# Two modulated attention layers followed by a top-two routed expert layer

A Trainium2 kernel in raw Bass, and a series of changes to it. Each change is traced through the code, then its result is given.

Each engine runs its own program, and semaphores order all traffic between them. The attention part walks 128 steps u, in four segments of 32, with groups of four row tiles. The sync queue stages query and key projections through `qd` and `kd` in DRAM and places queries into the two slots of `qE`, counted on `ld_q`. For the expert layer, `xg` and `yg` are DRAM buffers of 41 row tiles, zeroed by transfers that broadcast the zeroed tile `sq`; later `sq` becomes the output tile of `square`. After routing, Pool scatters token rows into `xg`, the experts run in passes that store to `yg`, and Pool gathers the results.

## The inputs

The reference program's inputs, by name, type and shape:

~~~text
L0_attn_x: float32 [2, 512, 256]
L0_attn_qkv_w: float32 [3072, 256]
L0_attn_qkv_b: float32 [3072]
L0_attn_out_w: float32 [256, 2048]
L0_attn_out_b: float32 [256]
L0_attn_sinks: float32 [32]
L0_ffn_ln1_w: float32 [256]
L0_ffn_wq: float32 [256, 2048]
L0_ffn_wk: float32 [256, 512]
L0_ffn_wv: float32 [256, 512]
L0_ffn_wo: float32 [2048, 256]
L0_ffn_ln2_w: float32 [256]
L0_ffn_gate_w: float32 [256, 8]
L0_ffn_w1: float32 [8, 256, 1024]
L0_ffn_w2: float32 [8, 1024, 256]
L0_ffn_w3: float32 [8, 256, 1024]
L0_c: float32 [2, 256]
L0_wmod: float32 [256, 1536]
~~~

## The kernel

This version passes the check below. Parts that the changes do not touch are left out, as marked.

~~~python
from contextlib import ExitStack
import concourse.bass as bass
from concourse import mybir
F32 = mybir.dt.float32
F32R = mybir.dt.float32r
U32 = mybir.dt.uint32
I32 = mybir.dt.int32
ALU = mybir.AluOpType
ACT = mybir.ActivationFunctionType
P = 128
BATCH, SEQ, D = 2, 512, 256
NT = BATCH * SEQ // P
TB = SEQ // P
KC = D // P
HD = 64
HALF = HD // 2
NKV, QM = 8, 4
HQ = QM * HD
QKV = HQ + 2 * HD
NE, FF = 8, 1024
NF = FF // P
EW = 2 * KC * FF + NF * D
EV = EW // 2
TP = 320
XT = -(-TP // P)
MAXP = 2 * NT * P // TP + NE
MAXT = ((MAXP + 1) * TP + XT * P + P - 1) // P - 2
NPC = 8
PC = EW // NPC
SCALE = HD ** -0.5
NEG = -1e30
EPS = 1e-5
NMOD = 6 * D
SEGU = NKV * TB
NU = 4 * SEGU
QUAD = 4 * TB
NQUAD = NU // QUAD
NG = NU // TB
def windowed(u):
    return u < 2 * SEGU
def keys(u):
    return min(u % TB + 1, 2) if windowed(u) else u % TB + 1
def first_key(u):
    return u % TB - keys(u) + 1
KT = [0]
for _u in range(NU):
    KT.append(KT[-1] + keys(_u))
def ahead(u):
# ... lines 49 to 51 left out
    if m in (6, 7):
        return ("k", quad + 1, m - 6) if quad + 1 < NQUAD else None
    for first, part in ((0, 2), (3, 3), (9, 4), (12, 5)):
        if m in (first, first + 1):
            g = 4 * quad + part
            return ("q", g, m - first) if g < NG else None
    return None
def turned(u):
    seg, r = divmod(u, SEGU)
    if r not in (14, 15):
        return ()
    return tuple(TB * (seg + 1) + 2 * (r - 14) + i for i in range(2))
# ... lines 64 to 69 left out
def by_scalar(item):
    kind, index, _ = item
    if kind == "q":
        return index >= NG // 2
    if kind == "k":
        return index >= NQUAD // 2
    return True
ITEM, HIGH, PAIR, OUT = {}, {}, {}, []
# ... lines 78 to 92 left out
BANKED = []
# ... lines 94 to 96 left out
WPAIRS = [k for k in PAIR if not by_scalar((k[0], k[1], 0)) and k != ("k", 0)]
TURN = {k: n + 1 for n, k in enumerate(WPAIRS)}
def build(nc, x, w_attn, wo_attn, b_attn, outb, sinks, w_ffn, wo_ffn, ln1, ln2, gate, w_moe,
          cT, wmod, rope_cos, rope_sin, mask_win, mask_causal, ident, expert_ids, before, xg, yg, out):
    qd = nc.dram_tensor("qd", (2, P, 4, SEQ), F32, kind="Internal").ap()
    kd = nc.dram_tensor("kd", (2, P, 4, SEQ), F32, kind="Internal").ap()
    ctx = ExitStack()
    with ctx:
        def sb(name, shape, dt=F32):
            return ctx.enter_context(nc.sbuf_tensor(name, shape, dt))
        of_attention = ExitStack()
        def sb_att(name, shape, dt=F32):
            return of_attention.enter_context(nc.sbuf_tensor(name, shape, dt))
        def sem(name):
            return ctx.enter_context(nc.semaphore(name))
        N_CONST = 12
# ... lines 113 to 123 left out
        hTl = sb("hTl", [P, KC, NT * P], F32R)
        sq = sb("sq", [P, D])
        ones = sb("ones", [P, P])
        cS = sb("cS", [P, KC * BATCH])
# ... lines 128 to 181 left out
        PROB = [QM * P * sum(range(1, t + 1)) for t in range(TB)]
        def probs(u, j):
            n = keys(u) * P
            at = PROB[u % TB] + j * n
            return pbuf[:, at:at + n]
        hb2 = sb("hb2", [P, TB, D])
        second = sb("second", [P, NT, D])
        def rows_of(t):
            return (hb if t < TB else hb2)[:, t % TB, :]
# ... lines 191 to 228 left out
        NR = 4
# ... lines 230 to 233 left out
        def raw_piece(q):
            at = q % (NPC // 2) * PC
            return (mrawV if q < NPC // 2 else mrawB)[:, at:at + PC]
        def bank(name):
            return ctx.enter_context(nc.psum_tensor(name, [P, 512], F32))
# ... lines 239 to 258 left out
        ld_before = sem("ld_before")
        st_zero = sem("st_zero")
        st_xg = sem("st_xg")
        st_y = sem("st_y")
        st_res = sem("st_res")
        v_seq = sem("v_seq")
# ... lines 265 to 344 left out
        def wait(eng, signal, value):
            if value > 0:
                eng.wait_ge(signal, value)
        def apart(eng):
            eng.nop(nofuse=True)
        def first_pass_of(eng, e):
            return eng.value_load(base_i[0:1, bass.ds(e, 1)], min_val=0, max_val=MAXP)
        def experts(eng, begin, one):
            for e in range(NE):
                first, end = first_pass_of(eng, e), first_pass_of(eng, e + 1)
                begin(e, first)
                with eng.Fori(first, end) as i:
                    one(e, i)
        @block.sync
        def _(sp):
            def load_wq(g):
                wait(sp, g_wq, g)
                w = (w_attn if g < NG // 2 else w_ffn)[g % NKV].rearrange("p (k c) -> p k c", k=KC)
                for k in range(KC):
                    for r in range(2):
                        dst = wqraw[:, k, r * P:(r + 1) * P]
                        if g < NG // 2:
                            src = w[:, k, 0:HQ].rearrange("p (h r d) -> p h r d", h=QM, r=2)[:, :, r, :]
                            dst = dst.rearrange("p (h d) -> p h d", h=QM)
                        else:
                            src = w[:, k, r * P:(r + 1) * P]
                        sp.dma_start(dst, src).then_inc(ld_wq, 16)
            def load_wkv(quad, which):
                wait(sp, g_wkv, 2 * quad + which)
                four = (w_attn if quad < NQUAD // 2 else w_ffn)[4 * (quad % 2):4 * (quad % 2) + 4]
                for k in range(KC):
                    at = k * QKV + HQ + which * HD
                    for r in range(2):
                        src = four[:, :, at + r * HALF:at + (r + 1) * HALF].rearrange("g p d -> p g d")
                        if which == 0 and quad < NQUAD // 2:
                            dst = wkvraw[:, k, r * P:(r + 1) * P].rearrange("p (g d) -> p g d", g=4)
                        else:
                            dst = wkvraw[:, k, :].rearrange("p (g r d) -> p g r d", g=4, r=2)[:, :, r, :]
                        sp.dma_start(dst, src).then_inc(ld_wkv, 16)
            def load_wo(g):
                wait(sp, g_wo, g)
                sp.dma_start(woraw[:, :], (wo_attn if g < NG // 2 else wo_ffn)[g % NKV]).then_inc(ld_wo, 16)
            def store_q(g):
                if g < NG // 2:
                    sp.wait_ge(g_pl, 2 * TURN["q", g])
                else:
                    sp.wait_ge(v_pj, ITEM["q", g, 1])
                wait(sp, ld_q, 64 * (g - 1))
                sp.dma_start(qd[g % 2], st[:, :, :, :].bitcast(F32).rearrange("p c r n -> p (c r) n")).then_inc(st_out, 16)
            def place_q(g):
                slot = g % 2
                sp.wait_ge(st_out, OUT[PAIR["q", g]])
                wait(sp, ld_q, 64 * g)
                wait(sp, s_S, 4 * QM * (g - 1))
                if g == 1:
                    sp.wait_ge(st_k, 16)
                if g < NG // 2:
                    for i in range(4):
                        sp.dma_start(qE[32 * i:32 * i + 32, slot, :, :].bitcast(F32),
                                     qd[slot, :, i, :].rearrange("(j d) n -> d j n", j=QM)).then_inc(ld_q, 16)
                else:
                    for c in range(2):
                        for r in range(2):
                            dst = qE[64 * c:64 * c + 64, slot, :, :].rearrange("p (i r) n -> p i r n", r=2)[:, :, r, :]
                            sp.dma_start(dst.bitcast(F32), qd[slot, 64 * r:64 * r + 64, 2 * c:2 * c + 2, :]).then_inc(ld_q, 16)
            def store_k(quad):
                slot = quad % 2
                if quad == 0:
                    sp.wait_ge(v_k0, 4)
                    sp.dma_start(kd[slot], st0.bitcast(F32).rearrange("p c r n -> p (c r) n")).then_inc(st_k, 16)
                    return
                if quad < NQUAD // 2:
                    sp.wait_ge(g_pl, 2 * TURN["k", quad])
                else:
                    sp.wait_ge(v_pj, ITEM["k", quad, 1])
                wait(sp, ld_kt, 64 * min(4 * (quad - 1), NG // 2) + 32 * max(4 * (quad - 1) - NG // 2, 0))
                sp.dma_start(kd[slot], st[:, :, :, :].bitcast(F32).rearrange("p c r n -> p (c r) n")).then_inc(st_out, 16)
            def place_k(g):
# ... lines 423 to 425 left out
                else:
                    sp.wait_ge(st_out, OUT[PAIR["k", quad]])
                wait(sp, ld_kt, 64 * min(g, NG // 2) + 32 * max(g - NG // 2, 0))
                wait(sp, s_S, 4 * QM * (g - 1))
                src = kd[quad % 2].rearrange("p (c r) n -> p c r n", c=2)
                if g < NG // 2:
                    for b in range(4):
                        sp.dma_start(kT[32 * b:32 * b + 32, g % 2, :, :].bitcast(F32),
# ... lines 434 to 455 left out
                sp.dma_start(dst[:, :, :], src).then_inc(ld_k, 16)
            for dst, src in ((idn[:, :], ident), (mcau[:, 0:2 * P], mask_causal[:, 0:2 * P]), (mcau[:, 2 * P:4 * P], mask_win)):
                sp.dma_start(dst, src).then_inc(ld_k, 16)
            sp.dma_start(ws[:, :, 1:3, :], wm[:, :, 1:3, :]).then_inc(ld_m, 16)
            for dst, src in ((sink_b, sinks), (outb_b, outb), (ln1_b, ln1), (ln2_b, ln2), (ids, expert_ids)):
                sp.dma_start(dst[:, :], src.partition_broadcast(P)).then_inc(ld_k, 16)
            b_v = b_attn.rearrange("(g c) -> g c", c=QKV)[:, HQ + HD:QKV].partition_broadcast(33)
            sp.dma_start(biasraw.rearrange("p (g d) -> p g d", g=NKV), b_v).then_inc(ld_k, 16)
            load_wkv(0, 1)
            load_wo(0)
            load_wq(1)
            store_q(0)
            place_q(0)
            store_k(0)
            place_k(0)
            load_wo(1)
            load_wq(2)
            load_wkv(1, 0)
            store_q(1)
            place_q(1)
            load_wq(3)
            def step(u):
                quad, m = divmod(u, QUAD)
                g = u // TB
                for at, part in ((3, 2), (5, 3), (12, 4), (15, 5)):
                    if m == at and 4 * quad + part < NG:
                        store_q(4 * quad + part)
                if m % TB == 0 and g + 1 < NG:
                    place_k(g + 1)
                    if g >= 1:
                        place_q(g + 1)
                if m == 1 and quad + 1 < NQUAD:
                    load_wkv(quad + 1, 1)
                for at, part in ((2, 4), (5, 5), (11, 6), (14, 7)):
                    if m == at and 4 * quad + part < NG:
                        load_wq(4 * quad + part)
                if m == 3 and quad + 2 < NQUAD:
                    load_wkv(quad + 2, 0)
                if m == 9 and quad + 1 < NQUAD:
                    store_k(quad + 1)
                for at, part in ((1, 1), (5, 2), (11, 3), (14, 4)):
                    if m == at and 1 < 4 * quad + part < NG:
                        load_wo(4 * quad + part)
            for u in range(NU):
                step(u)
            sp.wait_ge(s_ht, TB)
            sp.dma_start(before_s[:, :], before).then_inc(ld_before, 16)
            load_expert(0, range(NPC))
            sp.wait_ge(v_slot, 1)
            for e in range(1, NE):
                load_expert(e, range(NPC))
            for t in range(NT):
                sp.wait_ge(v_out, t + 1)
                sp.dma_start(out[t // TB, t % TB * P:(t % TB + 1) * P, :], xN[:, t, :]).then_inc(st_res, 16)
            sp.wait_ge(st_res, 16 * NT)
        @block.gpsimd
        def _(pool):
            G = nc.gpsimd
            GA, GB = modb[:, :, 2 * D:3 * D], modb[:, :, 5 * D:6 * D]
            gsign = cB[:, :, :].rearrange("p n q -> p (n q)").rearrange("p (b d) -> p b d", b=BATCH)
            done = [0]
            def link(ins):
                done[0] += 1
                ins.then_inc(g_seq, 1)
                pool.wait_ge(g_seq, done[0])
            def gate_rows(m, piece):
                if piece == 0:
                    link(G.tensor_scalar(gsign, m, 0.0, 2.0, ALU.is_ge, ALU.mult))
                elif piece == 1:
                    link(G.tensor_scalar(gsign, gsign, 1.0, None, ALU.subtract))
                elif piece == 2:
                    link(G.tensor_tensor(m, m, gsign, ALU.mult))
                elif piece == 3:
                    link(G.tensor_scalar(m, m, 0.25, None, ALU.max))
                else:
                    link(G.tensor_tensor(m, m, gsign, ALU.mult))
            def split_wq(g):
# ... lines 533 to 582 left out
            def out_low(u):
                pool.wait_ge(a_oh, u + 1)
                apart(pool)
                G.tensor_tensor(ol[:, u % 2, :], oS[:, u % 2, :], oh[:, u % 2, :], ALU.subtract).then_inc(g_ol, 1)
            def spread(u):
# ... lines 588 to 590 left out
                G.tensor_copy(rdenx[:, :].rearrange("p (h d) -> p h d", h=QM),
                              rden[:, u % 4, :].unsqueeze(2).broadcast_to([P, QM, HD])).then_inc(g_rx, 1)
            def residual(t):
                pool.wait_ge(v_ye, t + 1)
# ... lines 595 to 597 left out
            def step(u):
                quad, m = divmod(u, QUAD)
                seg, r = divmod(u, SEGU)
                if 0 <= u - 1 < 2 * SEGU:
                    sink_in(u - 1)
                if 0 <= u - 4 < NU:
                    out_low(u - 4)
                if 0 <= u - 2 < NU:
                    spread(u - 2)
                if u < NU:
                    for at, pair in ((2, ("q", 4 * quad + 2)), (5, ("q", 4 * quad + 3)), (8, ("k", quad + 1)),
                                     (11, ("q", 4 * quad + 4)), (14, ("q", 4 * quad + 5))):
                        if pair in TURN and m == at:
                            rope_high(pair)
                        if pair in TURN and m == at + 1:
                            rope_low(pair)
                    if m == 0:
                        split_wo(4 * quad) if quad else None
                        if quad + 1 < NQUAD:
                            split_wkv(quad + 1, 0)
                    if m == 1:
                        split_wq(4 * quad + 3)
                    if m == 3 and quad + 1 < NQUAD:
                        split_wkv(quad + 1, 1)
                    if m == 4:
                        split_wo(4 * quad + 1)
                        if quad + 1 < NQUAD:
                            split_wq(4 * quad + 4)
                    if m == 10:
                        split_wo(4 * quad + 2)
                        if quad + 1 < NQUAD:
                            split_wq(4 * quad + 5)
                    if m == 13:
                        split_wo(4 * quad + 3)
                        if quad + 1 < NQUAD:
                            split_wq(4 * quad + 6)
                    if seg in (1, 2) and 3 <= r < 3 + TB:
                        residual(TB * (seg - 1) + r - 3)
                    if seg in (0, 2) and 20 <= r < 25:
                        gate_rows(GA if seg == 0 else GB, r - 20)
            G.memset(sq[:, :], 0.0).then_inc(g_zero, 1)
            split_wq(0)
            split_wkv(0, 0)
            split_wkv(0, 1)
            pads = vpad[:, :, :, :, 0:8 * HD].rearrange("p a c t (g x) -> p (a c t) g x", x=2 * HD)[:, :, :, 0:HD]
            G.memset(pads.bitcast(F32), 0.0)
            G.memset(vpad[:, :, :, :, 8 * HD:9 * HD].rearrange("p a c t x -> p (a c t) x").bitcast(F32), 0.0).then_inc(g_pad, 1)
            rope_high(("q", 0))
            rope_low(("q", 0))
            split_wq(1)
            split_wo(0)
            rope_high(("q", 1))
            rope_low(("q", 1))
            split_wq(2)
            for u in range(NU + 4):
                step(u)
            pool.wait_ge(v_slot, 1)
            pool.wait_ge(st_zero, 16 * 15)
            for t in range(NT):
                for i in range(2):
                    n = i * NT + t
                    G.indirect_dma_start(xg[:, :], bass.IndirectOffsetOnAxis(ap=slots[:, n:n + 1], axis=0),
                                         rows_of(t), None).then_inc(st_xg, 16)
            pool.wait_ge(v_slot, 2)
            for i in range(2):
                pool.wait_ge(st_y, 32 * first_pass_of(pool, NE - 1 + i) + 48)
                apart(pool)
                for t in range(NT):
                    n = i * NT + t
                    G.indirect_dma_start(rows_of(t) if i == 0 else second[:, t, :], None, yg[:, :],
                                         bass.IndirectOffsetOnAxis(ap=slots_out[:, n:n + 1], axis=0))\
                     .then_inc(ld_g[i][t], 16)
        @block.tensor
        def _(pe):
            mm = nc.tensor.matmul
            turn = nc.tensor.transpose
            def modulation(n):
                c, b = n // BATCH, n % BATCH
                if b == 0:
                    pe.wait_ge(ld_c, 32) if c == 0 else pe.wait_ge(ld_m, 16)
                wait(pe, v_mod, n - 1)
                for k in range(KC):
                    last = mm(psS[n % 2][:, :], cB[:, k * BATCH + b, :], wmod_s[:, k, c * 512:(c + 1) * 512],
                              start=(k == 0), stop=(k == KC - 1))
                last.then_inc(s_mod, 1)
            def turn_trig():
                pe.wait_ge(ld_k, 16 * (N_CONST + 16))
                for i in range(2):
                    pe.wait_ge(a_trig, i + 1)
                    for t in range(TB):
                        last = turn(psX[i][:, t * P:(t + 1) * P], tmp[:, 2 + i, t * P:(t + 1) * P], idn[:, :])
                    last.then_inc(s_trig, 1)
            def begin_item(item, u=None):
                wait(pe, v_pj, ITEM[item] - 1)
                if u is not None and u >= 2:
                    pe.wait_ge(a_rx, min(u - 1, NU))
# ... lines 694 to 744 left out
            def project(item, u):
                kind, index, part = item
                if kind == "q":
                    project_q(index, part, u)
                elif kind == "k":
                    project_k(index, part, u)
                else:
                    project_v(index, part, u)
            def scores(u, j):
                h = QM * u + j
                wait(pe, v_max, h - 1)
                g = u // TB
                if j == 0 and u % TB == 0:
                    pe.wait_ge(ld_q, 64 * (g + 1))
                    pe.wait_ge(ld_kt, 64 * min(g + 1, NG // 2) + 32 * max(g + 1 - NG // 2, 0))
                n = keys(u) * P
                k0 = first_key(u) * P
# ... lines 762 to 799 left out
            def out_project(u):
                seg, t, g = u // SEGU, u % TB, u // TB
                pe.wait_ge(g_ol, u + 1)
                if t == 0:
                    pe.wait_ge(g_wo, g + 1)
                first = g % NKV == 0 and t % 2 == 0
                if first:
                    wait(pe, v_ye, TB * (seg - 1) + t + 2)
                n = 0
                for i in range(2):
                    for a, w in ((oh, woh), (ol, woh), (oh, wol)):
                        last = mm(psY[t // 2][:, t % 2 * D:(t % 2 + 1) * D], a[:, u % 2, i * P:(i + 1) * P],
                                  w[:, g % 2, i * D:(i + 1) * D], start=(first and n == 0),
                                  stop=(g % NKV == NKV - 1 and n == 5), skip_group_check=True)
                        n += 1
# ... lines 815 to 953 left out
            def down(e, i, f):
# ... lines 955 to 961 left out
                return last
            def begin(e, first):
                ready = NPC * first + NPC if e else NPC
                pe.wait_ge(w_hi, ready)
                pe.wait_ge(w_lo, ready)
                apart(pe)
# ... lines 968 to 991 left out
        def _(act):
            copy = lambda o, i: nc.scalar.activation(o, i, ACT.Copy)
            def root(n, b):
                act.wait_ge(v_var, n + 1)
                at = slice(0, NT) if b is None else slice(b * TB, (b + 1) * TB)
                nc.scalar.activation(sd[:, at], vare[:, at], ACT.Sqrt).then_inc(a_root, 1)
            def high(item):
                kind, index, part = item
                act.wait_ge(s_pj, ITEM[item])
                if kind == "f":
                    t = index % NT
                    copy(hTh[:, :, t * P:(t + 1) * P], psP[:, 0:D].rearrange("p (k n) -> p k n", k=KC)).then_inc(a_pj, 1)
                elif kind == "v":
                    if index >= 2:
                        act.wait_ge(s_PV, KT[QUAD * (index - 1)])
                    if index == 0 and part == 0:
                        act.wait_ge(g_pad, 1)
                    dst = vpad[:, index % 2, 0, part, HD:9 * HD].rearrange("p (g x) -> p g x", x=2 * HD)[:, :, 0:HD]
                    copy(dst, psP[:, 0:4 * HD].rearrange("p (g d) -> p g d", g=4)).then_inc(a_pj, 1)
                else:
                    if part == 0:
                        act.wait_ge(st_out, OUT[PAIR[kind, index] - 1])
                    copy(st[:, 0, part, :], psP[:, :]).then_inc(a_pj, 1)
            def exp_head(u, j):
                act.wait_ge(v_max, QM * u + j + 1)
                if j == 0:
                    wait(act, v_rden, u - 3)
                pj = probs(u, j)
                nc.scalar.activation(pj, pj, ACT.Exp, bias=nmax[:, u % 4, j:j + 1], scale=-1.0,
                                     accum_out=sums[:, u % 4, j:j + 1]).then_inc(a_exp, 1)
            def sink_exp(u):
                act.wait_ge(g_es, u + 1)
                wait(act, v_den, u - 3)
                nc.scalar.activation(esink[:, u % 4, :], esin[:, u % 4, :], ACT.Exp).then_inc(a_es, 1)
            def probs_hi(u, k):
                kt = KT[u] + k + 1
                act.wait_ge(s_X, kt)
                wait(act, s_PV, kt - 2)
                copy(pTh[:, kt % 2, :], psX[kt % 2][:, :]).then_inc(a_ph, 1)
            def scale_of(u):
                act.wait_ge(s_rx, u + 1)
                wait(act, v_os, u - 1)
                copy(rS[:, u % 2, :], psP[:, 0:2 * P]).then_inc(a_rx, 1)
            def out_hi(u):
                act.wait_ge(v_os, u + 1)
                wait(act, s_Y, u - 1)
                copy(oh[:, u % 2, :], oS[:, u % 2, :]).then_inc(a_oh, 1)
            squared = [0]
            def square(t, ready):
                act.wait_ge(*ready)
                if squared[0] == 0:
                    act.wait_ge(st_zero, 16 * 15)
                    act.wait_ge(st_y, 16)
                else:
                    act.wait_ge(a_sq, squared[0])
                squared[0] += 1
                nc.scalar.activation(sq[:, :], yN[:, t, :], ACT.Square, accum_out=ssq[:, t:t + 1]).then_inc(a_sq, 1)
            def clear(i):
                rows = (xg if i < 8 else yg).rearrange("(t p) d -> p t d", p=P)
                first, end = (MAXT + 2) * (i % 8) // 8, (MAXT + 2) * (i % 8 + 1) // 8
                act.dma_start(rows[:, first:end, :], sq[:, :].unsqueeze(1).broadcast_to([P, end - first, D]))\
                   .then_inc(st_zero if i < 15 else st_y, 16)
            def between(u):
                seg, r = divmod(u, SEGU)
                b = (seg - 1) % BATCH
                if seg == 0 and r % 2 == 1:
                    clear(r // 2)
                if seg in (1, 2):
                    if r == 8:
                        root(2 * seg - 1, b)
                    if r in (10, 11):
                        for i in range(2):
                            n = TB * (seg - 1) + 2 * (r - 10) + i
                            square(n, (v_u, n + 1))
                    if r == 12:
                        root(2 * seg, b)
                if seg == 3:
                    if r in (5, 6):
                        for i in range(2):
                            t = 2 * (r - 5) + i
                            square(t, (v_ye, 2 * TB + t + 1))
                    if r == 9:
                        root(5, b)
                if seg == 4 and r in (2, 4):
                    for i in range(2):
                        square(TB + r - 2 + i, (v_ye, 3 * TB + r - 1 + i))
            def step_window(u):
                item = ahead(u)
                nk = keys(u - 2) if u >= 2 else 0
                if u >= 1:
                    sink_exp(u - 1)
                if nk > 0:
                    probs_hi(u - 2, 0)
                exp_head(u, 0)
                if u >= 3:
                    out_hi(u - 3)
                if nk > 0:
                    scale_of(u - 2)
                if nk > 1:
                    probs_hi(u - 2, 1)
                exp_head(u, 1)
                if item and by_scalar(item):
                    high(item)
                exp_head(u, 2)
                exp_head(u, 3)
# ... lines 1097 to 1113 left out
                    exp_head(u, 1)
                if u - 3 < NU:
                    out_hi(u - 3)
                if item:
                    high(item)
                if nk > 2:
                    probs_hi(u - 2, 2)
                if nk > 3:
                    probs_hi(u - 2, 3)
                if now:
                    exp_head(u, 2)
                    exp_head(u, 3)
                between(u)
                if now:
                    for n in turned(u):
                        high(("f", n, 0))
            act.wait_ge(ld_c, 32)
            nc.scalar.activation(cE[:, :], cS[:, :], ACT.Exp, scale=-1.0).then_inc(a_ec, 1)
            b_q = b_attn.rearrange("(g c) -> c g", c=QKV)
            for j in range(4):
                for r in range(2):
                    at = j * HD + r * HALF
                    act.dma_start(bq[32 * j:32 * j + 32, r, :], b_q[at:at + HALF, :], allow_slow_non_contiguous=True).then_inc(ld_k, 16)
                    at = HQ + r * HALF
                    act.dma_start(bk[32 * j:32 * j + 32, r, :], b_q[at:at + HALF, j::4], allow_slow_non_contiguous=True).then_inc(ld_k, 16)
            act.wait_ge(ld_k, 16 * (N_CONST + 16))
            for i, src in ((0, costok), (1, sintok)):
                copy(tmp[:, 2 + i, :].rearrange("p (t j d) -> p t j d", t=TB, j=4),
                     src[:, :, HALF:HD].unsqueeze(2).broadcast_to([P, TB, 4, HALF])).then_inc(a_trig, 1)
            root(0, None)
            for t in range(TB):
                high(("f", t, 0))
            for i, dst in ((0, cosT), (1, sinT)):
                act.wait_ge(s_trig, i + 1)
                copy(dst[:, :], psX[i][:, :]).then_inc(a_trig, 1)
            act.wait_ge(v_seq, 1)
            copy(biasv[0:33, :], biasraw).then_inc(a_bias, 1)
            act.wait_ge(g_zero, 1)
            act.wait_ge(v_k0, 2)
            for r in range(2):
                act.wait_ge(v_k0, 2 + r)
                copy(st0[:, 0, r, :], tmp0[:, 2 * r, :]).then_inc(a_k0, 1)
            for t in range(TB):
                high(("v", 0, t))
            for u in range(NU + 5):
                if u < 2 * SEGU:
                    step_window(u)
                else:
                    step_causal(u)
            root(6, 1)
            for t in range(TB, NT):
                act.wait_ge(s_ht, t - TB + 1)
                copy(hTh[:, :, t * P:(t + 1) * P], psX[t % 2][:, 0:D].rearrange("p (k n) -> p k n", k=KC)).then_inc(a_hth, 1)
            act.wait_ge(v_lmax, 1)
            nc.scalar.activation(pr[:, :, :], logit[:, :, :], ACT.Exp).then_inc(a_rt, 1)
            def split_hi(e, q):
                act.wait_ge(ld_e[q], 16 * (e + 1))
                copy(wgt_hi[e % 2][:, q * PC:(q + 1) * PC], raw_piece(q)).then_inc(w_hi, 1)
            def load_tokens(i):
                act.dma_start(xin[:, :, :], xg[bass.ds(i * TP, XT * P), :].rearrange("(j p) d -> p j d", p=P))\
                   .then_inc(ld_xg, 16)
            def tokens_hi(i):
                act.wait_ge(s_x, i + 1)
                load_tokens(i + 1)
                for k in range(KC):
                    last = copy(xTh[:, k, :], psTr[k][:, 0:TP])
                last.then_inc(a_x, 1)
            def output(i):
                act.wait_ge(m_dn, i + 1)
                copy(ysbT[:, 0, :], psD[0][:, 0:TP]).then_inc(a_yd, 1)
            def store(i):
                act.wait_ge(s_yt, i + 1)
                act.wait_ge(st_y, 32 * i + 16)
                copy(ysb[:, 0:2, :], psTr[0][:, :].rearrange("p (j d) -> p j d", d=D)).then_inc(a_yo, 1)
                act.wait_ge(a_yo, i + 1)
                act.dma_start(yg[bass.ds(i * TP, 2 * P), :].rearrange("(j p) d -> p j d", p=P), ysb[:, 0:2, :])\
                   .then_inc(st_y, 16)
                act.wait_ge(v_yo, i + 1)
                act.dma_start(yg[bass.ds(i * TP + 2 * P, TP - 2 * P), :], ysb[XT * P - TP:P, 2, :]).then_inc(st_y, 16)
            def begin(e, first):
                apart(act)
            def one(e, i):
# ... lines 1196 to 1220 left out
        def _(dve):
            V = nc.vector
            reached = {}
            def link(ins, signal=v_seq):
                reached[signal.name] = reached.get(signal.name, 0) + 1
                ins.then_inc(signal, 1)
                dve.wait_ge(signal, reached[signal.name])
            def modulation_rows(n):
                c, b = n // BATCH, n % BATCH
                dve.wait_ge(s_mod, n + 1)
                V.tensor_copy(modb[:, b, c * 512:(c + 1) * 512], psS[n % 2][:, :]).then_inc(v_mod, 1)
            SA, CA, GA, SB, CB, GB = (modb[:, :, i * D:(i + 1) * D] for i in range(6))
            def modulate(dst, src, t, c, s):
                b = t // TB
                link(V.scalar_tensor_tensor(dst, src[:, t, :], mv[:, t, 0:1], c[:, b, :], ALU.subtract, ALU.mult))
                return V.scalar_tensor_tensor(dst, dst, rs[:, t:t + 1], s[:, b, :], ALU.mult, ALU.add)
            def finish_root(n, at):
                dve.wait_ge(a_root, n + 1)
                link(V.reciprocal(rs[:, at], sd[:, at]))
            def mean_square(n, at):
                dve.wait_ge(a_sq, n)
                link(V.tensor_scalar(vare[:, at], ssq[:, at], 1.0 / D, EPS, ALU.mult, ALU.add), v_var)
            def aggregate(tiles, at):
# ... lines 1244 to 1248 left out
                link(V.tensor_scalar(vare[:, at], mv[:, at, 1], EPS, None, ALU.add), v_var)
            def rope(pair, part):
                kind, index = pair
                dve.wait_ge(s_pj, ITEM[kind, index, part])
                if pair == ("k", 0):
                    dst = tmp0
                else:
                    dst = tmp
                    if part == 0:
                        wait(dve, g_pl, 2 * (TURN[pair] - 1))
                bias = bq[:, part, index % NKV:index % NKV + 1] if kind == "q" else bk[:, part, index % 2:index % 2 + 1]
                apart(dve)
                V.scalar_tensor_tensor(dst[:, 2 * part, :] if part == 0 else dst[:, 2, :], psP[:, :], bias, cosT[:, :],
                                       ALU.add, ALU.mult)
                ins = V.scalar_tensor_tensor(dst[:, 3, :] if part == 0 else dst[:, 1, :], psP[:, :], bias, sinT[:, :],
                                             ALU.add, ALU.mult)
                ins.then_inc(v_pj, 1)
            def low(item):
                kind, index, part = item
                dve.wait_ge(a_pj, HIGH[item])
                if kind == "f":
# ... lines 1270 to 1272 left out
                elif kind == "v":
                    lo, hi = (vpad[:, index % 2, c, part, HD:9 * HD].rearrange("p (g x) -> p g x", x=2 * HD)[:, :, 0:HD]
                              for c in (1, 0))
                    V.tensor_tensor(lo, psP[:, 0:4 * HD].rearrange("p (g d) -> p g d", g=4), hi, ALU.subtract).then_inc(v_pj, 1)
                else:
                    V.tensor_tensor(st[:, 1, part, :], psP[:, :], st[:, 0, part, :], ALU.subtract).then_inc(v_pj, 1)
            def take(item):
                if by_scalar(item):
                    low(item)
                else:
                    rope(item[:2], item[2])
# ... lines 1284 to 1301 left out
            def probs_lo(u, k):
                kt = KT[u] + k + 1
                dve.wait_ge(a_ph, kt)
                V.tensor_tensor(pTl[:, kt % 2, :], psX[kt % 2][:, :], pTh[:, kt % 2, :], ALU.subtract).then_inc(v_pl, 1)
# ... lines 1306 to 1316 left out
            def between(u):
                seg, r = divmod(u, SEGU)
                b = (seg - 1) % BATCH
                at = slice(b * TB, (b + 1) * TB)
                if seg >= 1 and r in (2, 4):
                    take_y(TB * (seg - 1) + r - 2)
                    take_y(TB * (seg - 1) + r - 1)
                if seg == 0 and r in (12, 13):
                    for i in range(2):
                        t = TB + 2 * (r - 12) + i
                        modulate(hb[:, t % TB, :], xN, t, CA, SA).then_inc(v_h, 1)
                if seg in (1, 2):
                    if 4 <= r <= 7:
                        t = b * TB + r - 4
                        dve.wait_ge(g_x, t + 1)
                        V.bn_stats(stats[:, t, :], xN[:, t, :]).then_inc(v_stat, 1)
                    if r == 7:
                        dve.wait_ge(v_stat, NT + TB * seg)
                        aggregate(range(b * TB, (b + 1) * TB), at)
                    if r in (9, 10):
                        if r == 9:
                            finish_root(2 * seg - 1, at)
                        for i in range(2):
                            t = b * TB + 2 * (r - 9) + i
                            modulate(yN[:, t, :], xN, t, CB, SB).then_inc(v_u, 1)
                    if r == 12:
                        mean_square(TB * seg, at)
                    if r in (13, 14):
                        if r == 13:
                            finish_root(2 * seg, at)
                        for i in range(2):
                            t = b * TB + 2 * (r - 13) + i
                            V.scalar_tensor_tensor(hb[:, t % TB, :], yN[:, t, :], rs[:, t:t + 1], ln1_b[:, :],
                                                   ALU.mult, ALU.mult).then_inc(v_h, 1)
                if seg == 3:
                    if r == 8:
                        mean_square(3 * TB, at)
                    if r in (12, 13):
                        if r == 12:
                            finish_root(5, at)
                        for i in range(2):
                            expert_features(2 * (r - 12) + i)
            def expert_features(t):
                V.scalar_tensor_tensor(rows_of(t), yN[:, t, :], rs[:, t:t + 1], ln2_b[:, :],
                                       ALU.mult, ALU.mult).then_inc(v_h, 1)
# ... lines 1362 to 1483 left out
            link(V.tensor_reduce(lmax[:, :], logit[:, :, :], mybir.AxisListType.X, ALU.max))
            link(V.tensor_tensor(logit[:, :, :], logit[:, :, :], lmax[:, :].unsqueeze(2).broadcast_to([P, NT, NE]),
                                 ALU.subtract), v_lmax)
            dve.wait_ge(a_rt, 1)
            link(V.tensor_reduce(prs[:, :], pr[:, :, :], mybir.AxisListType.X, ALU.add))
            link(V.reciprocal(prr[:, :], prs[:, :]))
            link(V.tensor_tensor(pr[:, :, :], pr[:, :, :], prr[:, :].unsqueeze(2).broadcast_to([P, NT, NE]), ALU.mult))
            for t in range(NT):
                last = V.max(top[:, t, :], pr[:, t, :])
# ... lines 1493 to 1498 left out
            link(V.reciprocal(topr[:, :], tops[:, :]))
            link(V.tensor_tensor(topw[:, :, :], top[:, :, 0:2], topr[:, :].unsqueeze(2).broadcast_to([P, NT, 2]), ALU.mult))
            idb = ids[:, :].unsqueeze(1).broadcast_to([P, NT, NE])
            for i, c in ((0, c0), (1, c1)):
                link(V.tensor_tensor(c[:, :, :], idb, topf[:, :, i:i + 1].broadcast_to([P, NT, NE]), ALU.is_equal))
            link(V.tensor_tensor(picked[:, :, :], c0[:, :, :], c1[:, :, :], ALU.add), v_pick)
            link(V.memset(runs[:, 0, :], 0.0))
# ... lines 1506 to 1514 left out
            link(V.tensor_tensor(slotf[:, :, :], psO[:, 0:NT * NE].rearrange("p (t e) -> p t e", e=NE),
                                 runs[:, 0:NT, :], ALU.add))
            link(V.tensor_tensor(above[:, :, :], runs[:, NT, :].unsqueeze(2).broadcast_to([P, NE, NT]),
                                 bound[:, :].unsqueeze(1).broadcast_to([P, NE, NT]), ALU.is_gt))
            link(V.tensor_reduce(ntil[:, :], above[:, :, :], mybir.AxisListType.X, ALU.add))
            for e in range(NE):
                link(V.tensor_tensor(base[:, e + 1:e + 2], base[:, e:e + 1], ntil[:, e:e + 1], ALU.add))
            link(V.tensor_copy(base_i[:, :], base[:, :]))
            link(V.scalar_tensor_tensor(slotf[:, :, :], base[:, 0:NE].unsqueeze(1).broadcast_to([P, NT, NE]), float(TP),
                                        slotf[:, :, :], ALU.mult, ALU.add))
            for i, c in ((0, c0), (1, c1)):
# ... lines 1526 to 1539 left out
            def split_lo(e, q, done):
                at = slice(q * PC, (q + 1) * PC)
                dve.wait_ge(w_hi, done + q + 1)
                V.tensor_tensor(wgt_lo[e % 2][:, at], raw_piece(q), wgt_hi[e % 2][:, at], ALU.subtract).then_inc(w_lo, 1)
# ... lines 1544 to 1548 left out
            def output(i):
                dve.wait_ge(m_dn, i + 1)
                V.tensor_copy(ysbT[:, 1, :], psD[1][:, 0:TP]).then_inc(v_yd, 1)
            def store(i):
                dve.wait_ge(s_yt, i + 1)
                dve.wait_ge(st_y, 32 * i + 16)
                V.tensor_copy(ysb[:, 2, :], psTr[1][:, 0:D]).then_inc(v_yo, 1)
            def begin(e, first):
                apart(dve)
            def one(e, i):
# ... lines 1559 to 1612 left out
def kernel(L0_attn_x, L0_attn_qkv_w, L0_attn_qkv_b, L0_attn_out_w, L0_attn_out_b, L0_attn_sinks,
# ... lines 1614 to 1619 left out
    def by_round(wq, wk, wv):
        a = np.concatenate([arr(wq).reshape(KC, P, NKV, HQ), arr(wk).reshape(KC, P, NKV, HD),
                            arr(wv).reshape(KC, P, NKV, HD)], 3)
        return a.transpose(2, 1, 0, 3).reshape(NKV, P, KC * QKV)
    def out_by_round(wo):
        return arr(wo).reshape(NKV, 2, P, D).transpose(0, 2, 1, 3).reshape(NKV, P, 2 * D)
# ... lines 1626 to 1652 left out
    for name, a in ins.items():
        arrays[f"in_{name}"] = np.ascontiguousarray(a)
        args.append(nc.dram_tensor(f"in_{name}", a.shape, mybir.dt.from_np(a.dtype), kind="ExternalInput").ap())
    for name in ("xg", "yg"):
        args.append(nc.dram_tensor(name, ((MAXT + 2) * P, D), F32, kind="Internal").ap())
    args.append(nc.dram_tensor("out_x", (BATCH, SEQ, D), F32, kind="ExternalOutput").ap())
# ... lines 1659 to 1662 left out
~~~

## The check

Each version is built for the chip and then run in the instruction-level simulator with its race detector on. The run must end, and the outputs must be finite and agree with the reference within bounds. A version can fail by a data race (a PSUM bank conflict among them), a semaphore race, a deadlock, NaN or inf, wrong values, a read of memory that it has not written, or a refusal by the build. The simulator fills memory that was never written with NaN and refuses most reads of bytes that still belong to an earlier tile.

## Change 1, to the kernel above

~~~diff
--- before.py
+++ after.py
@@ -652,7 +652,7 @@
             for u in range(NU + 4):
                 step(u)
             pool.wait_ge(v_slot, 1)
-            pool.wait_ge(st_zero, 16 * 15)
+            pool.wait_ge(st_zero, 16)
             for t in range(NT):
                 for i in range(2):
                     n = i * NT + t
~~~

The change lowers the `st_zero` count that the Pool queue awaits before scattering rows into `xg`, from 240 to 16. Two things are to be checked: whether every `clear` transfer into `xg` has landed, by way of `v_slot` and what precedes it, before the first `indirect_dma_start`, and whether the first `square` still waits for 240 on `st_zero` upstream of `v_slot`.

In segment 0 `between` calls `clear(r // 2)` for odd r from 1 to 31, so i runs from 0 to 15. Those with i < 8 write `xg`, and those with i < 15 add 16 each to `st_zero`, 240 in all. A count of 16 alone stands for at most one clear. Ahead of it stands `pool.wait_ge(v_slot, 1)`, which guards `slots`. Vector prepares them from `slotf`, which it writes after `dve.wait_ge(a_rt, 1)`, and `a_rt` comes from the `ACT.Exp` into `pr` that Activation issues after its loop over u.

That loop holds the first `square`, in segment 1 at r = 10, and it still executes `act.wait_ge(st_zero, 16 * 15)`. Since 240 is the sum of all fifteen increments, every one is complete; the Trainium skill's DMA page says a full 16 means all data landed.

The chain 240, `a_rt`, `slotf`, `v_slot` therefore puts all eight `xg` clears before the first scatter. At Pool's lowered wait `st_zero` already stands at 240, with no increment pending, so the wait has only one meaning.

Verdict: it passes the check.

Result: the version passed the check.

## Change 2, on top of change 1

~~~diff
--- before.py
+++ after.py
@@ -491,6 +491,9 @@
                         load_wq(4 * quad + part)
                 if m == 3 and quad + 2 < NQUAD:
                     load_wkv(quad + 2, 0)
+                for at, part in ((3, 2), (8, 3), (12, 4), (15, 5)):
+                    if m == at and 4 * quad + part < NG:
+                        place_q(4 * quad + part)
                 if m == 9 and quad + 1 < NQUAD:
                     store_k(quad + 1)
                 for at, part in ((1, 1), (5, 2), (11, 3), (14, 4)):
~~~

The change adds calls of `place_q` in the sync queue's `step` at m of 3, 8, 12 and 15, beside the existing call. Two things are to be checked: whether each `ld_q` threshold in `scores`, `store_q` and `place_q` equals the count of the placements it stands for, and whether no transfer writes a slot of `qE` while `scores` reads it.

Each `place_q` issues four transfers and adds 64 to `ld_q`. The prologue's `place_q(0)` and `place_q(1)` bring it to 128. At u = 3 the added loop calls `place_q(2)`; at u = 4, with g = 1, the existing `place_q(g + 1)` calls `place_q(2)` again. Both execute `wait(sp, ld_q, 64 * g)` with 128, which placements 0 and 1 satisfy, and both write slot 0 of `qE`. The second waits for none of the first's 64. The Trainium skill's DMA page says a shared queue does not order completion of two writes, so these writes to `qE` race.

`scores` for group 2 waits for 192, which the first copy alone supplies, so the second can write slot 0 during those reads; `wait(sp, s_S, 4 * QM * (g - 1))` is 16 and covers only group 0.

Both copies carry the same `qd[0]` bytes, so on a chip that pair would leave right values. The count can do harm: 256, group 3's threshold, is reached by the doubled placement. That matters only later, so the duplicate write is met first.

Verdict: it fails with a data race.

Result: the version failed with a data race.

~~~text
RaceCondition: Single-core race (core 0)
WRITE(qE) without proper synchronization with prior op WRITE(qE) that updates ld_q to 144, but this WRITE only waited on ld_q >= 128. Both are SDMA packets (numbered per (queue, engine) ring, over the whole run, in the order their producers registered them): prior is packets on HWDGE queue of SP (qSPDynamicHW) engines 0,1,2,3,4,5,6,7,8,9,10,11,12,13,14,15 (#78 on engine 0); current is packets on HWDGE queue of SP (qSPDynamicHW) engines 0,1,2,3,4,5,6,7,8,9,10,11,12,13,14,15 (#86 on engine 0): same ring (engine 0), but no packet from #78 up to (not including) #86 carries DMB or WB, and a bit on  [cut]
[cut]
~~~

## Change 3, on top of change 1

~~~diff
--- before.py
+++ after.py
@@ -1040,7 +1040,7 @@
             def square(t, ready):
                 act.wait_ge(*ready)
                 if squared[0] == 0:
-                    act.wait_ge(st_zero, 16 * 15)
+                    act.wait_ge(st_zero, 16)
                     act.wait_ge(st_y, 16)
                 else:
                     act.wait_ge(a_sq, squared[0])
@@ -1054,8 +1054,6 @@
             def between(u):
                 seg, r = divmod(u, SEGU)
                 b = (seg - 1) % BATCH
-                if seg == 0 and r % 2 == 1:
-                    clear(r // 2)
                 if seg in (1, 2):
                     if r == 8:
                         root(2 * seg - 1, b)
@@ -1149,6 +1147,10 @@
             act.wait_ge(v_seq, 1)
             copy(biasv[0:33, :], biasraw).then_inc(a_bias, 1)
             act.wait_ge(g_zero, 1)
+            act.dma_start(xg.rearrange("(t p) d -> p t d", p=P),
+                          sq[:, :].unsqueeze(1).broadcast_to([P, MAXT + 2, D])).then_inc(st_zero, 16)
+            act.dma_start(yg.rearrange("(t p) d -> p t d", p=P),
+                          sq[:, :].unsqueeze(1).broadcast_to([P, MAXT + 2, D])).then_inc(st_y, 16)
             act.wait_ge(v_k0, 2)
             for r in range(2):
                 act.wait_ge(v_k0, 2 + r)
~~~

The change replaces the sixteen `clear` transfers issued from `between` with two early transfers that zero all of `xg` and `yg`, and lowers the `st_zero` wait in `square`. Two things are to be checked: whether `sq` stays zero until both transfers have read it, and whether every wait on `st_zero` and `st_y` matches the increments now made.

Pool's `G.memset(sq[:, :], 0.0)` raises `g_zero`, and Activation passes `act.wait_ge(g_zero, 1)` before issuing both transfers. Each broadcasts `sq` over MAXT + 2 = 41 row tiles, the whole of its buffer. The write that ends the zeros is the `ACT.Square` in `square`, and its first call waits for `st_zero` at 16 and `st_y` at 16. Those are the full counts of the `xg` and the `yg` transfer, so both have finished with `sq` before it changes.

`st_zero` now receives 16 in total, from the `xg` transfer alone. The two waits on it, in `square` and on Pool before the scatter, both ask for 16, so each is reachable and means that `xg` is zeroed.

`st_y` starts at 16, formerly from `clear(15)` and now from the transfer over all of `yg`. Each pass adds 32 through the two transfers in `store`. The waits at `32 * i + 16` therefore still mean i completed calls of `store` after the zeroing, and the gather's 32n + 48 still means n + 1 calls.

Verdict: it passes the check.

Result: the version passed the check.
